# A change to a kernel

A Trainium2 kernel in Tile for eight cores. Each change is traced through the code before it is run; then its result is given, and at the end why.

## The inputs

From the reference program:

~~~python
kernel_name = 'mk_xattn_ffn_d1_seqx_r2_f4ff48'
~~~

The reference program's inputs, by name, type and shape, before any split over the cores:

~~~text
x: bfloat16 [2, 1024, 512]
ctx_768: bfloat16 [2, 2048, 384]
L0_xattn_ln1_g: bfloat16 [512]
L0_xattn_ln1_b: bfloat16 [512]
L0_xattn_ln2_g: bfloat16 [384]
L0_xattn_ln2_b: bfloat16 [384]
L0_xattn_Wq: bfloat16 [512, 512]
L0_xattn_bq: bfloat16 [512]
L0_xattn_Wk: bfloat16 [384, 512]
L0_xattn_bk: bfloat16 [512]
L0_xattn_Wv: bfloat16 [384, 512]
L0_xattn_bv: bfloat16 [512]
L0_xattn_Wo: bfloat16 [512, 512]
L0_xattn_bo: bfloat16 [512]
L0_ffn_q_node_w: bfloat16 [15, 512]
L0_ffn_q_node_b: bfloat16 [15]
L0_ffn_q_w1: bfloat16 [16, 512, 64]
L0_ffn_q_b1: bfloat16 [16, 64]
L0_ffn_q_w2: bfloat16 [16, 64, 512]
L0_ffn_q_b2: bfloat16 [16, 512]
L0_ffn_k_node_w: bfloat16 [15, 512]
L0_ffn_k_node_b: bfloat16 [15]
L0_ffn_k_w1: bfloat16 [16, 512, 64]
L0_ffn_k_b1: bfloat16 [16, 64]
L0_ffn_k_w2: bfloat16 [16, 64, 512]
L0_ffn_k_b2: bfloat16 [16, 512]
L0_ffn_v_node_w: bfloat16 [15, 512]
L0_ffn_v_node_b: bfloat16 [15]
L0_ffn_v_w1: bfloat16 [16, 512, 64]
L0_ffn_v_b1: bfloat16 [16, 64]
L0_ffn_v_w2: bfloat16 [16, 64, 512]
L0_ffn_v_b2: bfloat16 [16, 512]
~~~

## The kernel

This version passes the check below.

~~~python
import concourse.tile as tile
import concourse.bass as bass
from concourse import mybir
import numpy as np
from contextlib import ExitStack
from concourse.masks import make_identity
from concourse.kernels.custom_comms.operand import DstId, remote_transfer
from concourse.libnrt import (TRN2_NUM_CORES_PER_NODE, PhysicalAddress, get_dma_mask_from_physical,
                              logical_to_physical_core_id)
F32 = mybir.dt.float32
BF = mybir.dt.bfloat16
R = mybir.dt.float32r
H = mybir.dt.float16
AF = mybir.ActivationFunctionType
OP = mybir.AluOpType
AX = mybir.AxisListType
EPS = 1e-5
BIG = 1e30
GROUPS = [list(range(8))]
def input_shard_spec():
    return {"x": ("core_a", ("core_b", "hbm"), None), "ctx_768": ("core_a", ("core_b", "hbm"), None)}
def arm_phys(arm, rank):
    lg = arm.logical - arm.logical % 8 + rank
    lg = lg % TRN2_NUM_CORES_PER_NODE
    return logical_to_physical_core_id(lg, arm.node_id_4, trn_type="TRN2")
def exchange(tc, pieces, everyone=True):
    outs = [piece[0] for piece in pieces]
    with tc.collective(replica_groups=GROUPS, shared_outs=outs, sems=1 + len(pieces)) as cc:
        passed = cc.remote_sem_update_broadcast(cc.sems[-1]).ins
        for arm in tc.SwitchCoreId([mybir.EngineType.Pool], n=4 * TRN2_NUM_CORES_PER_NODE):
            me = arm.logical % 8
            for (out, src, targets, count), sem in zip(pieces, cc.sems):
                taken, transfers = 0, []
                for rank, dst, engines in targets(me):
                    phys = arm_phys(arm, rank)
                    free = get_dma_mask_from_physical(arm.pa.phys, phys) & ~taken
                    mask = sum([1 << e for e in range(16) if free >> e & 1][:engines])
                    assert bin(mask).count("1") == engines
                    taken |= mask
                    pa = PhysicalAddress.from_phys(phys)
                    transfers.append(remote_transfer(dst_ids=[DstId(rid=pa.rid, pnc=pa.pnc)], dma_engine_mask=mask,
                                                     remote_sem=sem.sem, src=src, dst=dst))
                cc.remote_dma_fused(transfers)
            if not everyone and me == 0:
                for (out, src, targets, count), sem in zip(pieces, cc.sems):
                    cc.wait_inc(sem, count, acquire=[out])
        if everyone:
            for (out, src, targets, count), sem in zip(pieces, cc.sems):
                cc.wait_inc(sem, count, acquire=[out])
        cc.wait_inc(cc.sems[-1], passed.remote_sem_inc(), acquire=outs[-1:])
def to_group(out, src):
    return out, src, lambda me: [(me - me % 4 + i, out[:, me % 4], 4) for i in range(4)], 16
def to_first(out, src):
    return out, src, lambda me: [(0, out[:, me], 8)], 64
def routing_tree():
    tree = np.zeros((96, 96), np.float32)
    for i in range(3):
        for leaf in range(16):
            n = 0
            for lv in range(4):
                right = leaf >> (3 - lv) & 1
                tree[32 * i + n, 32 * i + leaf] = 1.0 if right else -1.0
                n = 2 * n + 1 + right
    return tree
def kernel(tc, ins, outs):
    with ExitStack() as es:
        es.enter_context(tc.manual_schedule())
        emit(tc, ins, outs, es)
def emit(tc, ins, outs, es):
    nc = tc.nc
    V, S, G, T = nc.vector, nc.scalar, nc.gpsimd, nc.tensor
    x = ins["x"]
    ctx = ins["ctx_768"]
    def W(n):
        h = ins["L0_xattn_" + n]
        return h[tuple(slice(None) for _ in h.shape)]
    def F(t, n):
        h = ins["L0_ffn_" + t + "_" + n]
        return h[tuple(slice(None) for _ in h.shape)]
    sb = es.enter_context(tc.tile_pool(name="sb", bufs=1))
    wk = es.enter_context(tc.tile_pool(name="wk", bufs=2))
    ps = es.enter_context(tc.tile_pool(name="ps", bufs=8, space=bass.MemoryType.PSUM))
    ea_cm = tc.tile_pool(name="ea", bufs=1)
    ea = ea_cm.__enter__()
    def pst(shape, dt=F32):
        return ps.tile(shape, dt, name="pb", tag="pb")
    def tile_t(t):
        return slice(128 * t, 128 * t + 128)
    S.preload_act_table_set("natural_log_exp_and_others")
    xt = sb.tile([128, 2, 512], BF, name="xt")
    nc.sync.dma_start(out=xt[:], in_=x[0].rearrange("(t p) d -> p t d", p=128))
    cx = ea.tile([128, 4, 384], BF, name="cx")
    nc.sync.dma_start(out=cx[:], in_=ctx[0].rearrange("(t p) d -> p t d", p=128))
    idb = sb.tile([128, 128], BF, name="idb")
    make_identity(nc, idb[:])
    rows = sb.tile([6, 512], BF, name="rows")
    V.memset(rows[:], 0.0)
    for i, (n, c) in enumerate([("ln1_g", 512), ("ln1_b", 512), ("bq", 512), ("ln2_g", 384), ("ln2_b", 384), ("bv", 512)]):
        nc.sync.dma_start(out=rows[i:i + 1, 0:c], in_=W(n).rearrange("(a d) -> a d", a=1))
    xho = ea.tile([128, 4, 384], H, name="xho")
    xhTo = ea.tile([128, 3, 512], H, name="xhTo")
    x1T = ea.tile([128, 2, 4, 256], BF, name="x1T")
    qT = ea.tile([128, 2, 4, 256], BF, name="qT")
    wkT = ea.tile([128, 4, 384], BF, name="wkT")
    wvT = ea.tile([128, 4, 384], BF, name="wvT")
    wqb = ea.tile([128, 4, 512], BF, name="wqb")
    nc.sync.dma_start(out=wqb[:], in_=W("Wq").rearrange("(k p) e -> p k e", p=128))
    wkb = ea.tile([128, 3, 512], BF, name="wkb")
    nc.sync.dma_start(out=wkb[:], in_=W("Wk").rearrange("(k p) e -> p k e", p=128))
    wvb = ea.tile([128, 3, 512], BF, name="wvb")
    nc.sync.dma_start(out=wvb[:], in_=W("Wv").rearrange("(k p) e -> p k e", p=128))
    wob = ea.tile([128, 4, 512], BF, name="wob")
    nc.sync.dma_start(out=wob[:], in_=W("Wo").rearrange("(k p) e -> p k e", p=128))
    bo1 = sb.tile([1, 512], BF, name="bo1")
    nc.sync.dma_start(out=bo1[:], in_=W("bo").rearrange("(a d) -> a d", a=1))
    Sc = ea.tile([128, 2, 2048], F32, name="Sc")
    uT = ea.tile([128, 2, 3, 256], H, name="uT")
    xhT = ea.tile([128, 4, 1536], H, name="xhT")
    xh = ea.tile([128, 4, 1536], H, name="xh")
    PT = ea.tile([128, 2, 16, 128], H, name="PT")
    Pm = ea.tile([128, 2, 2048], H, name="Pm")
    wvo = ea.tile([128, 2, 3, 512], BF, name="wvo")
    warm = sb.tile([128, 512], BF, name="warm")
    V.memset(warm[:], 0.0)
    idf = sb.tile([128, 128], F32, name="idf")
    V.tensor_copy(idf[:], idb[:])
    idh = sb.tile([128, 128], H, name="idh")
    V.tensor_copy(idh[:], idb[:])
    eps1 = sb.tile([128, 1], F32, name="eps1")
    V.memset(eps1[:], EPS * EPS)
    eps2 = sb.tile([128, 1], F32, name="eps2")
    V.memset(eps2[:], EPS)
    ones = sb.tile([1, 128], BF, name="ones")
    V.memset(ones[:], 1.0)
    nodw = sb.tile([96, 512], BF, name="nodw")
    nodb = sb.tile([1, 96], BF, name="nodb")
    b1t = sb.tile([96, 64], BF, name="b1t")
    b2m = {t: sb.tile([96, 512], BF, name="b2m" + t) for t in "qkv"}
    V.memset(nodw[:], 0.0)
    V.memset(nodb[:], 0.0)
    V.memset(b1t[:], 0.0)
    for t in "kvq":
        V.memset(b2m[t][:], 0.0)
    for i, t in enumerate("qkv"):
        nc.sync.dma_start(out=nodw[32 * i:32 * i + 15, :], in_=F(t, "node_w"))
        nc.sync.dma_start(out=nodb[:, 32 * i:32 * i + 15], in_=F(t, "node_b").rearrange("(a d) -> a d", a=1))
        nc.sync.dma_start(out=b1t[32 * i:32 * i + 16, :], in_=F(t, "b1"))
        nc.sync.dma_start(out=b2m[t][32 * i:32 * i + 16, :], in_=F(t, "b2"))
    treef = sb.tile([96, 96], F32, name="treef")
    table = nc.inline_tensor(routing_tree())
    nc.sync.dma_start(out=treef[:], in_=table[:, :])
    w1 = {t: sb.tile([128, 4, 16, 64], BF, name="w1" + t) for t in "kvq"}
    w2 = {t: sb.tile([128, 8, 512], BF, name="w2" + t) for t in "kvq"}
    def load_w(t):
        for k in range(4):
            nc.sync.dma_start(out=w1[t][:, k], in_=F(t, "w1")[:, 128 * k:128 * k + 128, :].rearrange("l p h -> p l h"))
        nc.sync.dma_start(out=w2[t][:], in_=F(t, "w2").rearrange("l h o -> (l h) o").rearrange("(k p) o -> p k o", p=128))
    def stats(src, out_mv):
        st = wk.tile([128, 6], F32, name="st", tag="st", bufs=4)
        V.bn_stats(out=st[:], in_=src)
        V.bn_aggr(out=out_mv, in_=st[:])
    p = pst([128, 512])
    for i in range(16):
        T.matmul(p[:], warm[:, 0:128], warm[:], start=True, stop=True)
    vecb = sb.tile([128, 4, 6], BF, name="vecb")
    vecf = sb.tile([128, 4, 6], F32, name="vecf")
    g1, g2 = vecf[:, :, 0], vecf[:, :, 3]
    cmv = sb.tile([128, 4, 2], F32, name="cmv")
    crs = sb.tile([128, 4], F32, name="crs")
    cnb = sb.tile([128, 4], F32, name="cnb")
    xmv = sb.tile([128, 2, 2], F32, name="xmv")
    xr = sb.tile([128, 2], F32, name="xr")
    xn = wk.tile([128, 2, 512], F32, name="xn", tag="xn", bufs=1)
    def ctx_rstd(sl):
        S.activation(crs[:, sl], cmv[:, sl, 1], AF.Ln, bias=eps2[:])
        S.activation(crs[:, sl], crs[:, sl], AF.Exp, scale=-0.5)
    def ctx_shift(sl):
        V.scalar_tensor_tensor(cnb[:, sl], cmv[:, sl, 0], -1.0, crs[:, sl], op0=OP.mult, op1=OP.mult)
    def ctx_norm(i):
        G.tensor_scalar(xho[:, i, :], cx[:, i, :], crs[:, i:i + 1], cnb[:, i:i + 1], op0=OP.mult, op1=OP.add)
    for t in range(2):
        stats(xt[:, t, :], xmv[:, t, :])
    S.activation(xr[:], xmv[:, :, 1], AF.Ln, bias=eps1[:], scale=1.0 + EPS)
    S.activation(xr[:], xr[:], AF.Exp, scale=-0.5)
    stats(cx[:, 0, :], cmv[:, 0, :])
    for t in range(2):
        V.tensor_scalar(xn[:, t, :], xt[:, t, :], xmv[:, t, 0:1], xr[:, t:t + 1], op0=OP.subtract, op1=OP.mult)
    stats(cx[:, 1, :], cmv[:, 1, :])
    ctx_rstd(slice(0, 2))
    px = []
    for kk in range(2):
        p = pst([128, 2, 256])
        for k in range(2):
            for t in range(2):
                T.transpose(p[:, k, tile_t(t)], xn[:, t, 128 * (2 * kk + k):128 * (2 * kk + k) + 128], idf[:])
        px.append(p)
    p = pst([128, 4, 6], BF)
    for k in range(4):
        T.transpose(p[:, k, :], rows[:, 128 * k:128 * k + 128], idb[0:6, 0:6])
    V.tensor_copy(vecf[:], p[:])
    V.tensor_copy(vecb[:], p[:])
    ctx_shift(slice(0, 2))
    ctx_norm(0)
    ctx_norm(1)
    for K in range(4):
        p = px[K // 2]
        S.activation(x1T[:, 0, K, :], p[:, K % 2, :], AF.Copy, scale=g1[:, K:K + 1])
        if K < 2:
            stats(cx[:, 2 + K, :], cmv[:, 2 + K, :])
        if K == 1:
            ctx_rstd(slice(2, 4))
        V.scalar_tensor_tensor(x1T[:, 1, K, :], p[:, K % 2, :], g1[:, K:K + 1], x1T[:, 0, K, :],
                               op0=OP.mult, op1=OP.subtract)
        if K == 2:
            ctx_shift(slice(2, 4))
            ctx_norm(2)
    S.activation(xho[:, 3, :], cx[:, 3, :], AF.Identity, scale=crs[:, 3:4], bias=cnb[:, 3:4])
    def tposed(dst, src):
        for e in range(0, 4, 2):
            p = pst([128, 2, 384], BF)
            for ee in range(2):
                for k in range(3):
                    T.transpose(p[:, ee, 128 * k:128 * k + 128], src[:, k, 128 * (e + ee):128 * (e + ee) + 128], idb[:])
            (V.tensor_copy if e == 0 else S.copy)(dst[:, e:e + 2, :], p[:])
    bqv = sb.tile([128, 4], F32, name="bqv")
    p = pst([128, 4])
    for e in range(4):
        for k in range(4):
            T.matmul(p[:, e:e + 1], wqb[:, k, tile_t(e)], vecb[:, k, 1:2], start=(k == 0), stop=(k == 3))
    V.tensor_tensor(bqv[:], p[:], vecf[:, :, 2], op=OP.add)
    tposed(wkT, wkb)
    pq = [pst([128, 256]) for e in range(4)]
    def query(h):
        for e in range(4):
            for k in range(4):
                T.matmul(pq[e][:], wqb[:, k, tile_t(e)], x1T[:, h, k, :], start=(h == 0 and k == 0), stop=(h == 1 and k == 3))
    query(0)
    for d in range(3):
        p = pst([128, 4, 128], H)
        for i in range(4):
            T.transpose(p[:, i, :], xho[:, i, 128 * d:128 * d + 128], idh[:])
        if d == 1:
            S.copy(xhTo[:, d, :], p[:].rearrange("p a b -> p (a b)"))
        else:
            V.tensor_copy(xhTo[:, d, :], p[:].rearrange("p a b -> p (a b)"))
    exchange(tc, [to_group(xhT[:], xhTo[:].rearrange("p a b -> p (a b)")), to_group(xh[:], xho[:].rearrange("p a b -> p (a b)"))])
    query(1)
    for e in range(4):
        S.activation(qT[:, 0, e, :], pq[e][:], AF.Identity, bias=bqv[:, e:e + 1])
        V.scalar_tensor_tensor(qT[:, 1, e, :], pq[e][:], bqv[:, e:e + 1], qT[:, 0, e, :], op0=OP.add, op1=OP.subtract)
    tv = sb.tile([128, 4], F32, name="tv")
    pv = pst([128, 4])
    for e in range(4):
        for k in range(3):
            T.matmul(pv[:, e:e + 1], wvb[:, k, tile_t(e)], vecb[:, k, 4:5], start=(k == 0), stop=(k == 2))
    V.tensor_tensor(tv[:], pv[:], vecf[:, :, 5], op=OP.add)
    tvp = sb.tile([128, 2, 4], BF, name="tvp")
    V.tensor_copy(tvp[:, 0], tv[:])
    V.tensor_tensor(tvp[:, 1], tv[:], tvp[:, 0], op=OP.subtract)
    pc = pst([128, 512])
    T.matmul(pc[:], ones[:], bo1[:], start=True, stop=False)
    for h in range(2):
        for e in range(4):
            T.matmul(pc[:], tvp[:, h, e:e + 1].to_broadcast([128, 128]), wob[:, e, :], start=False, stop=(h == 1 and e == 3))
    def fold(d):
        p = pst([128, 512])
        for e in range(4):
            T.matmul(p[:], wvT[:, e, tile_t(d)], wob[:, e, :], start=(e == 0), stop=(e == 3))
        return p
    def fold_out(d, p):
        S.activation(wvo[:, 0, d, :], p[:], AF.Copy, scale=g2[:, d:d + 1])
        V.scalar_tensor_tensor(wvo[:, 1, d, :], p[:], g2[:, d:d + 1], wvo[:, 0, d, :], op0=OP.mult, op1=OP.subtract)
    for d in range(3):
        p = pst([128, 256])
        for h in range(2):
            for e in range(4):
                T.matmul(p[:], wkT[:, e, tile_t(d)], qT[:, h, e, :], start=(h == 0 and e == 0), stop=(h == 1 and e == 3))
        S.activation(uT[:, 0, d, :], p[:], AF.Copy, scale=g2[:, d:d + 1])
        V.scalar_tensor_tensor(uT[:, 1, d, :], p[:], g2[:, d:d + 1], uT[:, 0, d, :], op0=OP.mult, op1=OP.subtract)
    for t in "kvq":
        V.memset(w1[t][0:1, 0, 0, 0:1], 0.0)
        load_w(t)
    tposed(wvT, wvb)
    SC1 = 512 ** -0.5
    rl = sb.tile([128, 2], F32, name="rl")
    nms = {}
    x1 = sb.tile([128, 2, 512], F32, name="x1")
    xc = sb.tile([128, 2, 512], F32, name="xc")
    def cross(t, between):
        mx = wk.tile([128, 4], F32, name="mx", tag="mx")
        for c in range(4):
            p = pst([128, 512])
            for h in range(2):
                for d in range(3):
                    T.matmul(p[:], uT[:, h, d, tile_t(t)], xhT[:, c, 512 * d:512 * d + 512],
                             start=(h == 0 and d == 0), stop=(h == 1 and d == 2))
            V.tensor_scalar(Sc[:, t, 512 * c:512 * c + 512], p[:], SC1, None, op0=OP.mult, op1=OP.max,
                            accum_out=mx[:, c:c + 1])
            between(c)
        nm = wk.tile([128, 1], F32, name="nm", tag="nm")
        V.tensor_reduce(nm[:], mx[:], axis=AX.X, op=OP.max, negate=True)
        nms[t] = nm
    lsum = sb.tile([128, 2, 2], F32, name="lsum")
    def soft(t):
        for h in range(2):
            S.activation(Pm[:, t, 1024 * h:1024 * h + 1024], Sc[:, t, 1024 * h:1024 * h + 1024], AF.Exp,
                         bias=nms[t][:], accum_out=lsum[:, t, h:h + 1])
    def row_scale(t):
        ls = wk.tile([128, 1], F32, name="ls", tag="ls")
        V.tensor_tensor(ls[:], lsum[:, t, 0:1], lsum[:, t, 1:2], op=OP.add)
        V.reciprocal(rl[:, t:t + 1], ls[:])
    def flip(t, h):
        p = pst([128, 8, 128], H)
        for i in range(8):
            T.transpose(p[:, i, :], Pm[:, t, 1024 * h + 128 * i:1024 * h + 128 * i + 128], idh[:])
        V.tensor_copy(PT[:, t, 8 * h:8 * h + 8, :], p[:])
    po, oTs, x1p = {}, {}, {}
    def pv_half(t, h):
        if h == 0:
            po[t] = pst([128, 3, 128])
        for d in range(3):
            if h == 1 and d == 0:
                oTs[t] = wk.tile([128, 2, 3, 128], BF, name="oT", tag="oT")
            for i in range(8 * h, 8 * h + 8):
                T.matmul(po[t][:, d, :], xh[:, i // 4, 384 * (i % 4) + 128 * d:384 * (i % 4) + 128 * d + 128], PT[:, t, i, :],
                         start=(d == 0 and i == 0), stop=(d == 2 and i == 15))
    def pair(t):
        for d in range(3):
            S.copy(oTs[t][:, 0, d], po[t][:, d])
            V.tensor_tensor(oTs[t][:, 1, d], po[t][:, d], oTs[t][:, 0, d], op=OP.subtract)
    def project(t, parts):
        if t not in x1p:
            x1p[t] = pst([128, 512])
        for n in parts:
            a, b = ((0, 0), (0, 1), (1, 0))[n]
            for d in range(3):
                T.matmul(x1p[t][:], oTs[t][:, a, d, :], wvo[:, b, d, :], start=(n == 0 and d == 0), stop=(n == 2 and d == 2))
    zh = sb.tile([128, 2, 512], H, name="zh")
    zl = sb.tile([128, 2, 512], H, name="zl")
    zT = sb.tile([128, 2, 4, 256], H, name="zT")
    selT = sb.tile([96, 256], BF, name="selT")
    zst = {}
    def residual(t):
        V.scalar_tensor_tensor(x1[:, t, :], x1p[t][:], rl[:, t:t + 1], xc[:, t, :], op0=OP.mult, op1=OP.add)
        mv = wk.tile([128, 2], F32, name="mv", tag="mv")
        stats(x1[:, t, :], mv[:])
        zr = wk.tile([128, 1], F32, name="zr", tag="zr")
        S.activation(zr[:], mv[:, 1:2], AF.Ln, bias=eps2[:])
        S.activation(zr[:], zr[:], AF.Exp, scale=-0.5)
        zst[t] = (mv, zr)
    def znorm(t):
        mv, zr = zst[t]
        zf = wk.tile([128, 512], F32, name="zf", tag="zf")
        V.tensor_scalar(zf[:], x1[:, t, :], mv[:, 0:1], zr[:], op0=OP.subtract, op1=OP.mult)
        S.copy(zh[:, t, :], zf[:])
        V.tensor_tensor(zl[:, t, :], zf[:], zh[:, t, :], op=OP.subtract)
    def zflip(t, h):
        zz = (zh, zl)[h]
        p = pst([128, 4, 128], H)
        for k in range(4):
            T.transpose(p[:, k, :], zz[:, t, 128 * k:128 * k + 128], idh[:])
        V.tensor_copy(zT[:, h, :, tile_t(t)], p[:])
    rt = {}
    def route_a(t):
        pr = pst([96, 128])
        for h in range(2):
            for k in range(4):
                T.matmul(pr[:], nwT[:, k, :], zT[:, h, k, tile_t(t)], start=(h == 0 and k == 0), stop=(h == 1 and k == 3))
        bits = wk.tile([96, 128], BF, name="bits", tag="bits")
        V.tensor_scalar(bits[:], pr[:], nb[:], 0.5, op0=OP.is_ge, op1=OP.subtract)
        rt[t] = bits
    def route_b(t):
        pl = pst([96, 128])
        T.matmul(pl[:], tree[:], rt[t][:], start=True, stop=True)
        V.tensor_scalar(selT[:, tile_t(t)], pl[:], 1.75, None, op0=OP.is_ge)
    nwT = sb.tile([128, 4, 96], BF, name="nwT")
    nb = sb.tile([96, 1], F32, name="nb")
    pf = {}
    def between0(c):
        if c < 2:
            V.tensor_tensor(xc[:, c, :], pc[:], xt[:, c, :], op=OP.add)
    def between1(c):
        if c == 0:
            p = pst([128, 4, 96], BF)
            for k in range(4):
                T.transpose(p[:, k, :], nodw[:, 128 * k:128 * k + 128], idb[0:96, 0:96])
            V.tensor_copy(nwT[:], p[:])
            p = pst([96, 1])
            T.matmul(p[:], nodb[:], ones[:, 0:1], start=True, stop=True)
            V.tensor_scalar(nb[:], p[:], -1.0, None, op0=OP.mult)
        else:
            d = c - 1
            if d < 2:
                fold_out(d, pf[d])
    cross(0, between0)
    soft(0)
    pf[0] = fold(0)
    pf[1] = fold(1)
    tree = sb.tile([96, 96], BF, name="tree")
    G.tensor_copy(tree[:], treef[:])
    bm = {}
    for i, t in (1, "k"), (2, "v"), (0, "q"):
        bm[t] = sb.tile([96, 16, 64], BF, name="bm" + t)
        G.memset(bm[t][:], 0.0)
        r = slice(32 * i, 32 * i + 16)
        G.affine_select(out=bm[t][r], in_=b1t[r, :].unsqueeze(1).to_broadcast([16, 16, 64]),
                        pattern=[[-1, 16], [0, 64]], compare_op=OP.is_equal, fill=-BIG, base=0, channel_multiplier=1)
    cross(1, between1)
    soft(1)
    flip(0, 0)
    flip(0, 1)
    pf[2] = fold(2)
    fold_out(2, pf[2])
    row_scale(0)
    pv_half(0, 0)
    flip(1, 0)
    pv_half(0, 1)
    flip(1, 1)
    pair(0)
    pv_half(1, 0)
    project(0, (0, 1, 2))
    pv_half(1, 1)
    residual(0)
    znorm(0)
    pair(1)
    project(1, (0, 1))
    zflip(0, 0)
    project(1, (2,))
    row_scale(1)
    residual(1)
    zflip(0, 1)
    ea_cm.__exit__(None, None, None)
    la = es.enter_context(tc.tile_pool(name="la", bufs=1, reuse_waits="tile"))
    hTs = {t: la.tile([128, 8, 256], H, name="hT" + t) for t in "kvq"}
    kT = la.tile([128, 4, 256], H, name="kT")
    vv = la.tile([128, 2, 512], H, name="vv")
    q2 = la.tile([128, 4, 256], H, name="q2")
    kTa = la.tile([128, 4, 1024], H, name="kTa")
    va = la.tile([128, 4, 1024], H, name="va")
    cnt = [0]
    def relu(o, i):
        cnt[0] += 1
        if cnt[0] % 2:
            S.activation(o, i, AF.Relu)
        else:
            V.tensor_scalar(o, i, 0.0, None, op0=OP.max)
    def up(ty, t, half):
        p = pst([128, 4, 128])
        for jj in range(4):
            for k in range(4):
                T.matmul(p[:, jj, :], w1[ty][:, k, 8 * half + 2 * jj:8 * half + 2 * jj + 2, :].rearrange("p a b -> p (a b)"),
                         zT[:, 0, k, tile_t(t)], start=(jj == 0 and k == 0), stop=False)
        return p
    def mask(ty, t, half, p):
        for jj in range(4):
            j = 4 * half + jj
            T.matmul(p[:, jj, :], bm[ty][:].rearrange("p a b -> p (a b)")[:, tile_t(j)], selT[:, tile_t(t)],
                     start=False, stop=(jj == 3))
        relu(hTs[ty][:, 4 * half:4 * half + 4, tile_t(t)], p[:])
    def hidden(ty, t):
        pp = [up(ty, t, h) for h in range(2)]
        for h in range(2):
            mask(ty, t, h, pp[h])
    def out_t(ty, dst, t):
        p = pst([128, 4, 128])
        for o in range(4):
            T.matmul(p[:, o, :], b2m[ty][:, tile_t(o)], selT[:, tile_t(t)], start=True, stop=False)
            for j in range(8):
                T.matmul(p[:, o, :], w2[ty][:, j, tile_t(o)], hTs[ty][:, j, tile_t(t)], start=False, stop=(j == 7))
        if t == 0:
            S.copy(dst[:, :, tile_t(t)], p[:])
        else:
            V.tensor_copy(dst[:, :, tile_t(t)], p[:])
    k0 = up("k", 0, 0)
    route_a(0)
    k1 = up("k", 0, 1)
    route_b(0)
    v0 = up("v", 0, 0)
    mask("k", 0, 0, k0)
    mask("k", 0, 1, k1)
    v1 = up("v", 0, 1)
    znorm(1)
    mask("v", 0, 0, v0)
    mask("v", 0, 1, v1)
    zflip(1, 0)
    out_t("k", kT, 0)
    zflip(1, 1)
    k0 = up("k", 1, 0)
    route_a(1)
    k1 = up("k", 1, 1)
    route_b(1)
    v0 = up("v", 1, 0)
    mask("k", 1, 0, k0)
    mask("k", 1, 1, k1)
    v1 = up("v", 1, 1)
    out_t("k", kT, 1)
    exchange(tc, [to_group(kTa[:], kT[:].rearrange("p a b -> p (a b)"))])
    mask("v", 1, 0, v0)
    mask("v", 1, 1, v1)
    q0 = up("q", 0, 0)
    for t in range(2):
        p = pst([128, 512])
        T.matmul(p[:], selT[:, tile_t(t)], b2m["v"][:], start=True, stop=False)
        for j in range(8):
            T.matmul(p[:], hTs["v"][:, j, tile_t(t)], w2["v"][:, j, :], start=False, stop=(j == 7))
        if t == 0:
            S.copy(vv[:, t, :], p[:])
        else:
            V.tensor_copy(vv[:, t, :], p[:])
    exchange(tc, [to_group(va[:], vv[:].rearrange("p a b -> p (a b)"))])
    kTv = kTa[:].rearrange("p r (d n) -> p r d n", d=4)
    vav = va[:].rearrange("p r (t o) -> p r t o", t=2)
    ob_all = [la.tile([128, 8, n], BF, name="oball%d" % i) for i, n in enumerate((512, 256, 256))]
    ob = [la.tile([128, n], BF, name="ob%d" % i) for i, n in enumerate((512, 256, 256))]
    P2 = [la.tile([128, 1024], H, name="P2%d" % t) for t in range(2)]
    PT2 = [la.tile([128, 8, 128], H, name="PT2%d" % t) for t in range(2)]
    ls2 = sb.tile([128, 2, 2], F32, name="ls2")
    r2 = sb.tile([128, 2], F32, name="r2")
    for buf in ob_all:
        G.memset(buf[:], 0.0)
    def scores(t):
        mx = wk.tile([128, 2], F32, name="mx2", tag="mx2")
        pp = []
        for c in range(2):
            p = pst([128, 2, 256])
            for d in range(4):
                T.matmul(p[:], q2[:, d, tile_t(t)], kTv[:, 2 * c:2 * c + 2, d, :], start=(d == 0), stop=(d == 3))
            V.tensor_reduce(mx[:, c:c + 1], p[:].rearrange("p a b -> p (a b)"), axis=AX.X, op=OP.max)
            pp.append(p)
        nm = wk.tile([128, 1], F32, name="nm2", tag="nm2")
        V.tensor_tensor(nm[:], mx[:, 0:1], mx[:, 1:2], op=OP.max)
        V.tensor_scalar(nm[:], nm[:], -SC1, None, op0=OP.mult)
        for c in range(2):
            S.activation(P2[t][:, 512 * c:512 * c + 512], pp[c][:].rearrange("p a b -> p (a b)"), AF.Exp, bias=nm[:],
                         scale=SC1, accum_out=ls2[:, t, c:c + 1])
    def flip2(t, c):
        p = pst([128, 4, 128], H)
        for i in range(4):
            T.transpose(p[:, i, :], P2[t][:, 512 * c + 128 * i:512 * c + 128 * i + 128], idh[:])
        V.tensor_copy(PT2[t][:, 4 * c:4 * c + 4, :], p[:])
    def norm2(t):
        V.tensor_tensor(r2[:, t:t + 1], ls2[:, t, 0:1], ls2[:, t, 1:2], op=OP.add)
        V.reciprocal(r2[:, t:t + 1], r2[:, t:t + 1])
    def mix(t, i, cols):
        n = cols.stop - cols.start
        p = pst([128, n])
        for c in range(8):
            T.matmul(p[:], PT2[t][:, c, :], vav[:, c // 2, c % 2, cols], start=(c == 0), stop=(c == 7))
        V.scalar_tensor_tensor(ob[i][:], p[:], r2[:, t:t + 1], x1[:, t, cols], op0=OP.mult, op1=OP.add)
    def store(t, i, cols):
        for b in range(2):
            nc.sync.dma_start(out=outs[0][b].rearrange("(r t p) d -> t p r d", t=2, p=128)[t][:, :, cols],
                              in_=ob_all[i][:, 4 * b:4 * b + 4])
    q1 = up("q", 0, 1)
    mask("q", 0, 0, q0)
    mask("q", 0, 1, q1)
    q0 = up("q", 1, 0)
    out_t("q", q2, 0)
    q1 = up("q", 1, 1)
    scores(0)
    mask("q", 1, 0, q0)
    mask("q", 1, 1, q1)
    norm2(0)
    out_t("q", q2, 1)
    flip2(0, 0)
    flip2(0, 1)
    scores(1)
    mix(0, 0, slice(0, 512))
    exchange(tc, [to_first(ob_all[0][:], ob[0][:])], everyone=False)
    store(0, 0, slice(0, 512))
    flip2(1, 0)
    flip2(1, 1)
    norm2(1)
    mix(1, 1, slice(0, 256))
    mix(1, 2, slice(256, 512))
    exchange(tc, [to_first(ob_all[i][:], ob[i][:]) for i in (1, 2)], everyone=False)
    store(1, 1, slice(0, 256))
    store(1, 2, slice(256, 512))
~~~

## The check

Each version is built for the chip and then run in the instruction-level simulator with its race detector on. The run must end, and the outputs must be finite and agree with the reference within bounds. A version can fail by a data race, a semaphore race, a deadlock, NaN or inf, wrong values, a read of memory that it has not written, or a refusal by the build. The simulator fills memory that was never written with NaN and refuses most reads of bytes that still belong to an earlier tile. Tile gives a tile its slot at its first write; tiles of one tag take their slots in the order in which the code first writes them, while other ready work may be reordered; a deadlock over slots is found when the kernel is built.

## Change 1, to the kernel above

~~~diff
--- before.py
+++ after.py
@@ -187,13 +187,10 @@
         V.tensor_scalar(xn[:, t, :], xt[:, t, :], xmv[:, t, 0:1], xr[:, t:t + 1], op0=OP.subtract, op1=OP.mult)
     stats(cx[:, 1, :], cmv[:, 1, :])
     ctx_rstd(slice(0, 2))
-    px = []
-    for kk in range(2):
-        p = pst([128, 2, 256])
-        for k in range(2):
-            for t in range(2):
-                T.transpose(p[:, k, tile_t(t)], xn[:, t, 128 * (2 * kk + k):128 * (2 * kk + k) + 128], idf[:])
-        px.append(p)
+    px = [pst([128, 256]) for k in range(4)]
+    for k in range(4):
+        for t in range(2):
+            T.transpose(px[k][:, tile_t(t)], xn[:, t, tile_t(k)], idf[:])
     p = pst([128, 4, 6], BF)
     for k in range(4):
         T.transpose(p[:, k, :], rows[:, 128 * k:128 * k + 128], idb[0:6, 0:6])
@@ -202,16 +199,15 @@
     ctx_shift(slice(0, 2))
     ctx_norm(0)
     ctx_norm(1)
+    for i in (2, 3):
+        stats(cx[:, i, :], cmv[:, i, :])
     for K in range(4):
-        p = px[K // 2]
-        S.activation(x1T[:, 0, K, :], p[:, K % 2, :], AF.Copy, scale=g1[:, K:K + 1])
-        if K < 2:
-            stats(cx[:, 2 + K, :], cmv[:, 2 + K, :])
+        S.activation(x1T[:, 0, K, :], px[K][:], AF.Copy, scale=g1[:, K:K + 1])
+        if K == 0:
+            ctx_rstd(slice(2, 4))
+        V.scalar_tensor_tensor(x1T[:, 1, K, :], px[K][:], g1[:, K:K + 1], x1T[:, 0, K, :],
+                               op0=OP.mult, op1=OP.subtract)
         if K == 1:
-            ctx_rstd(slice(2, 4))
-        V.scalar_tensor_tensor(x1T[:, 1, K, :], p[:, K % 2, :], g1[:, K:K + 1], x1T[:, 0, K, :],
-                               op0=OP.mult, op1=OP.subtract)
-        if K == 2:
             ctx_shift(slice(2, 4))
             ctx_norm(2)
     S.activation(xho[:, 3, :], cx[:, 3, :], AF.Identity, scale=crs[:, 3:4], bias=cnb[:, 3:4])
@@ -229,10 +225,19 @@
             T.matmul(p[:, e:e + 1], wqb[:, k, tile_t(e)], vecb[:, k, 1:2], start=(k == 0), stop=(k == 3))
     V.tensor_tensor(bqv[:], p[:], vecf[:, :, 2], op=OP.add)
     tposed(wkT, wkb)
+    tv = sb.tile([128, 4], F32, name="tv")
+    pv = pst([128, 4])
+    for e in range(4):
+        for k in range(3):
+            T.matmul(pv[:, e:e + 1], wvb[:, k, tile_t(e)], vecb[:, k, 4:5], start=(k == 0), stop=(k == 2))
+    V.tensor_tensor(tv[:], pv[:], vecf[:, :, 5], op=OP.add)
+    tvp = sb.tile([128, 2, 4], BF, name="tvp")
+    V.tensor_copy(tvp[:, 0], tv[:])
+    V.tensor_tensor(tvp[:, 1], tv[:], tvp[:, 0], op=OP.subtract)
     pq = [pst([128, 256]) for e in range(4)]
     def query(h):
-        for e in range(4):
-            for k in range(4):
+        for k in range(4):
+            for e in range(4):
                 T.matmul(pq[e][:], wqb[:, k, tile_t(e)], x1T[:, h, k, :], start=(h == 0 and k == 0), stop=(h == 1 and k == 3))
     query(0)
     for d in range(3):
@@ -248,20 +253,6 @@
     for e in range(4):
         S.activation(qT[:, 0, e, :], pq[e][:], AF.Identity, bias=bqv[:, e:e + 1])
         V.scalar_tensor_tensor(qT[:, 1, e, :], pq[e][:], bqv[:, e:e + 1], qT[:, 0, e, :], op0=OP.add, op1=OP.subtract)
-    tv = sb.tile([128, 4], F32, name="tv")
-    pv = pst([128, 4])
-    for e in range(4):
-        for k in range(3):
-            T.matmul(pv[:, e:e + 1], wvb[:, k, tile_t(e)], vecb[:, k, 4:5], start=(k == 0), stop=(k == 2))
-    V.tensor_tensor(tv[:], pv[:], vecf[:, :, 5], op=OP.add)
-    tvp = sb.tile([128, 2, 4], BF, name="tvp")
-    V.tensor_copy(tvp[:, 0], tv[:])
-    V.tensor_tensor(tvp[:, 1], tv[:], tvp[:, 0], op=OP.subtract)
-    pc = pst([128, 512])
-    T.matmul(pc[:], ones[:], bo1[:], start=True, stop=False)
-    for h in range(2):
-        for e in range(4):
-            T.matmul(pc[:], tvp[:, h, e:e + 1].to_broadcast([128, 128]), wob[:, e, :], start=False, stop=(h == 1 and e == 3))
     def fold(d):
         p = pst([128, 512])
         for e in range(4):
@@ -270,6 +261,7 @@
     def fold_out(d, p):
         S.activation(wvo[:, 0, d, :], p[:], AF.Copy, scale=g2[:, d:d + 1])
         V.scalar_tensor_tensor(wvo[:, 1, d, :], p[:], g2[:, d:d + 1], wvo[:, 0, d, :], op0=OP.mult, op1=OP.subtract)
+    tposed(wvT, wvb)
     for d in range(3):
         p = pst([128, 256])
         for h in range(2):
@@ -280,7 +272,11 @@
     for t in "kvq":
         V.memset(w1[t][0:1, 0, 0, 0:1], 0.0)
         load_w(t)
-    tposed(wvT, wvb)
+    pc = pst([128, 512])
+    T.matmul(pc[:], ones[:], bo1[:], start=True, stop=False)
+    for h in range(2):
+        for e in range(4):
+            T.matmul(pc[:], tvp[:, h, e:e + 1].to_broadcast([128, 128]), wob[:, e, :], start=False, stop=(h == 1 and e == 3))
     SC1 = 512 ** -0.5
     rl = sb.tile([128, 2], F32, name="rl")
     nms = {}
~~~

### Trace

**Step 1. The diff, hunk by hunk.**
- Hunk 1: `px` becomes four PSUM tiles `[128, 256]` of tag `pb` instead of two `[128, 2, 256]`. The source slice becomes `xn[:, t, tile_t(k)]`.
- Hunk 2: `stats` of `cx` tiles 2 and 3 moves ahead of the `x1T` loop. `ctx_rstd(slice(2, 4))` moves to K == 0 and `ctx_shift`/`ctx_norm(2)` to K == 1. Reads become `px[K][:]`.
- Hunk 3: `tv`, `pv` and `tvp` move up to just after `tposed(wkT, wkb)`. The loops of `query` swap, so k is outer and e inner.
- Hunk 4: the old `tv`/`pv`/`tvp` block and the old `pc` block go away after `qT`.
- Hunk 5: `tposed(wvT, wvb)` now stands before the `uT` loop.
- Hunk 6: at the old place of `tposed(wvT, wvb)`, after `load_w`, stands the `pc` block.

**Step 2. The `px` indices.** The old source column was `128 * (2 * kk + k)`. For kk=0, k=0 that is 0; for kk=0, k=1 it is 128; for kk=1, k=1 it is 384. The new `tile_t(k)` gives 0:128, 128:256 and 384:512 for k = 0, 1, 3. The destination was `p[:, k, tile_t(t)]` and is now `px[k][:, tile_t(t)]`, with t = 0 and 1 covering columns 0 to 255. The reader takes `px[K][:]`, `[128, 256]`, into `x1T[:, 0, K, :]`, also `[128, 256]`. Could a column be unwritten? Both t run for each k, so all 256 columns are filled. Input, identity and output of the transpose are all F32. A tile takes 1 KiB of a 2 KiB bank, so the two transposes share one bank, and neither accumulates onto the other's columns. Content is as before.

**Step 3. PSUM slots of tag `pb`, in the order of first writes.** Tile 1 is the warm tile; 2–5 are `px[0..3]`; 6 is the vector transpose; 7 is the `bqv` tile; 8 and 9 come from `tposed(wkT)`; 10 is `pv`; 11–14 are `pq[0..3]`; 15–17 are the `xhTo` transposes; 18 and 19 come from `tposed(wvT)`; 20–22 are the `uT` tiles; 23 is `pc`; 24–27 are the four of `cross(0)`.

There are eight slots. Does any tile need a slot whose holder is last read later in the code?
- Tile 9 follows tile 1, which has only its 16 matmuls.
- By tile 10, `px[0]` has been read by both K = 0 instructions, which stand earlier.
- By tiles 11–13, `px[1..3]` have been read, in the same earlier loop. By tile 14, tile 6 has been read by the two copies into `vecf` and `vecb`.
- Tile 15 follows 7, read by the `bqv` add; 16 and 17 follow 8 and 9, read by the `wkT` copies.
- Tile 18 follows `pv`, read by `V.tensor_tensor(tv[:], pv[:], ...)`, now before `query(0)`.
- By tile 19, `pq[0]` has been read, and by 20–22 `pq[1..3]`. Their readers are the `qT` pairs, which stand after `query(1)` and before the moved `tposed(wvT, wvb)`.
- By tile 23 (`pc`), tile 15 has been read by the `xhTo` copy.
- Tile 31 is the eighth after `pc`. `between0` reads `pc` at c = 0 and c = 1, after tiles 24 and 25.

Every holder's last reader precedes the new first write in the code, so slot waits point backwards only.

**Step 4. The statistics.** `ctx_rstd(slice(2, 4))` reads `cmv[:, 2:4, 1]`. Who writes it? `for i in (2, 3): stats(cx[:, i, :], cmv[:, i, :])` now stands in full before the loop, so at K == 0 both columns are written. `ctx_shift(slice(2, 4))` at K == 1 reads `crs[:, 2:4]`, written at K == 0, and writes `cnb`. `ctx_norm(2)` follows it directly. The ScalarE instruction for `xho[:, 3, :]` reads `crs[:, 3:4]` and `cnb[:, 3:4]` after the loop. The `st` tag has four buffers; the six `stats` calls each end in `bn_aggr` before the next call, so the tag cannot block. Order holds.

**Step 5. Two engines on one `px` bank.** ScalarE reads `px[K]` in the activation and VectorE reads it in `scalar_tensor_tensor`. Could they meet? The VectorE instruction also reads `x1T[:, 0, K, :]`, which that activation writes, so it comes after it. ScalarE may be on `px[K+1]` meanwhile, which is another bank. VectorE has one PSUM tensor input here, and `x1T` and the `g1` scalar are in SBUF, within the limit of one that the Trainium skill's PSUM page sets.

**Step 6. Interleaved accumulation in `query`.** With k outer, the order is (k=0: e=0,1,2,3), (k=1: e=0..3), up to k=3. Four groups are open at once. The PSUM page warns that a second group's first matmul clears the written bits of an open group in the same bank. Do two groups share a bank? `pq = [pst([128, 256]) for e in range(4)]` makes four tiles, and PSUM tiles are padded to a bank, so each has its own. `start` is true only for h = 0, k = 0, which is the first write of each `pq[e]`. `stop` is true at h = 1, k = 3. Middle trip h=0, k=2, e=1 adds to `pq[1]` with `wqb[:, 2, 128:256]` and `x1T[:, 0, 2, :]`, the right pair. Per bank the order of k is still 0, 1, 2, 3, so even the rounding is unchanged. The tiles between `query(0)` and `query(1)` are 15–17, which sit in other banks.

**Step 7. The moved `pv`/`tvp` block.** It reads `wvb`, loaded near the top, and `vecb[:, k, 4:5]` and `vecf[:, :, 5]`, written by the two copies before the `x1T` loop. Columns e of `pv` are groups in one bank, run one after another: e = 0 ends at k = 2 before e = 1 starts. A clear removes bits and keeps data, so finished columns survive. The later `def pv_half` is a different name, so `pv` does not collide.

**Step 8. The moved `pc` block.** It reads `ones`, `bo1`, `tvp` and `wob`. All are written earlier: `tvp` in the block of step 7, the others at the top. The first matmul with `start=True` covers 512 columns, the eight others add, and the last, h=1 and e=3, stops. The nearest reader is `between0(0)`, after it. No reader of `pc` stood between its old place and the new one.

**Step 9. The moved `tposed(wvT, wvb)`.** Its source `wvb` is loaded; its result `wvT` is read only in `fold`, first called after `cross(0)`. It uses `idb`, BF16 in and BF16 out, two `[128, 384]` blocks per tile: 1536 bytes, within one bank. Its ScalarE and VectorE copies sit after `qT` and before `uT` on those queues; the transposes that they await need only slots whose readers come earlier (step 3).

**Step 10. Exchange and the reuse of `ea`.** The first `exchange` keeps its place after the `xhTo` copies. Neither it nor any semaphore count is altered. No moved access touches `xhT` or `xh`. The moved readers of `ea` tiles (`wvb`, `wob`, `wvT`) all stay before `ea_cm.__exit__`, and `la` reuses that space under per-tile waits. The code that lays out `ea` is not printed, but the order of its `tile()` calls and the sizes are unchanged, as is the size of `sb`.

**Step 11. Weighing.** The riskiest new access is the interleaved accumulation into `pq[e]`, closed by the list that gives each e its own `pst` tile. Next is slot pressure from the two extra `px` tiles and the moved `pc`, closed by the backward-pointing waits of step 3. No fault remains on the printed lines; the forecast is a pass.

Verdict before the run: it passes the check (chance of passing: 94 in 100).

### Result

The version passed the check.

## Why change 1 passed

A near version read memory that it had not written, or went out of bounds:

~~~text
concourse.bass_interp.WorkerFailure: Worker process crashed during simulation: 1 (exit code 1), 2 (exit code 1), 3 (exit code 1), 4 (exit code 1), 5 (exit code 1), 6 (exit code 1), 7 (exit code 1), 8 (exit code 1)
Worker 1 raised RuntimeError: Attempt to read data for sbuf tensor crs_214 (id: 50) accessed memory that's uninitialized
(The other workers' errors are in this exception's `raised`, and on stderr.)
~~~

From that version to this one:

~~~diff
--- before.py
+++ after.py
@@ -204,9 +204,9 @@
     for K in range(4):
         S.activation(x1T[:, 0, K, :], px[K][:], AF.Copy, scale=g1[:, K:K + 1])
-        if K == 1:
+        if K == 0:
             ctx_rstd(slice(2, 4))
         V.scalar_tensor_tensor(x1T[:, 1, K, :], px[K][:], g1[:, K:K + 1], x1T[:, 0, K, :],
                                op0=OP.mult, op1=OP.subtract)
-        if K == 0:
+        if K == 1:
             ctx_shift(slice(2, 4))
             ctx_norm(2)
~~~

The second context half is the place that could most easily have broken. `ctx_shift(slice(2, 4))` reads `crs[:, 2:4]`, and only `ctx_rstd(slice(2, 4))` writes those two columns.

In this version `ctx_rstd` stands under `if K == 0:` and `ctx_shift` with `ctx_norm(2)` under `if K == 1:`, so the write comes one trip before the read. The input of `ctx_rstd`, `cmv[:, 2:4, 1]`, is written in full by `for i in (2, 3): stats(...)` ahead of the loop.

The near version differs only in having the two conditions swapped. Its trip K == 0 would run `ctx_shift` on `crs[:, 2:4]`, before K == 1 fills it. The message names the tensor, `crs_214`, and says the memory is uninitialized; it does not name the instruction, but `ctx_shift` is the first reader of those columns in that order. Tile orders a read behind a write that comes earlier in the code, and cannot supply a write that comes later.

The rule comes from the check's terms and the message: a version can fail by a read of memory never written. In the kernel before the change the order was K == 1 for `ctx_rstd` and K == 2 for `ctx_shift`, which protected it likewise. The simulator's pass settles nothing about a chip.

The trace in hindsight. The forecast was right. Step 4 decided it: it asked "Who writes it?" of `cmv[:, 2:4, 1]`, and it found `crs[:, 2:4]` "written at K == 0" and read at K == 1, which is the order the near version reverses. No conclusion of a step proves to be false. One detail of step 10 is wrong: it lists `wvT` among the tiles of the moved readers, but the moved `tposed(wvT, wvb)` writes `wvT`, and the list leaves out the moved `stats` reads of `cx`; all of these still stand before `ea_cm.__exit__`. Step 4's "six `stats` calls" counts those up to the loop; `residual` makes two more later. Step 11 ranked another access as riskiest and did not mention this order, though step 4 had closed it. Step 10 rested on a layout of `ea` that is not printed, and the pass settles that doubt for the simulator.

To carry over. When the calls that write and read a statistic are hung on loop-trip conditions, and those conditions are changed, list for each column the trip of its write and the trip of its first read, and check that the write stands first.
